# Interleaving the first two row blocks, rescheduling the xw build and its PSUM banks, and double-buffering the output rows

A Trainium2 kernel in raw Bass, reviewed for correctness before it was run.

## The reference

~~~python
import numpy as np
import jax
import jax.numpy as jnp
def _softmax(x, axis=-1):
    return jax.nn.softmax(x, axis=axis)
def _gelu(x):
    return jax.nn.gelu(x, approximate=True)
def _silu(x):
    return jax.nn.silu(x)
def _sigmoid(x):
    return jax.nn.sigmoid(x)
def _layernorm(x, axis=-1, eps=1e-05):
    m = jnp.mean(x, axis=axis, keepdims=True)
    v = jnp.var(x, axis=axis, keepdims=True)
    return (x - m) / jnp.sqrt(v + eps)
def _scatter_add(tgt, idx, src, axis=0):
    return tgt.at[idx].add(src)
def _segment_sum(src, seg, n):
    return jax.ops.segment_sum(src, seg, n)
kernel_name = 'mk_adj_resnorm_d1_adj_r2_64b2d9'
def setup_inputs(seed: int=0):
    np.random.seed(seed)
    _w = jnp.asarray
    def _rec_inputs():
        import jax
        import jax.numpy as jnp
        _gk = jax.random.key(seed)
        x = -0.0002928 + 1 * jax.random.normal(jax.random.fold_in(_gk, 1), (8192, 256), jnp.float32)
        _a = jax.random.bernoulli(jax.random.fold_in(_gk, 2), 0.000244141, (8192, 8192))
        _a = jnp.logical_or(_a, jnp.eye(8192, dtype=bool))
        _af = _a.astype(jnp.float32)
        _af = _af * jax.random.uniform(jax.random.fold_in(_gk, 3), (8192, 8192), jnp.float32, 0.05, 1)
        adj = _af
        return (x, adj)
    x, adj = _rec_inputs()
    def _L0_gnn_setup():
        import jax, jax.numpy as jnp
        import numpy as np
        def _bin_sign(v):
            return jnp.sign(v)
        def _bin_sign_z(v):
            return jnp.maximum(jnp.sign(v), 0.0)
        key = jax.random.key(seed)
        k1, k2, k3 = jax.random.split(key, 3)
        N, D_IN, D_OUT = (4096, 256, 256)
        x = jax.random.normal(k1, (N, D_IN), dtype=jnp.float32)
        support = jax.random.uniform(k2, (N, N), dtype=jnp.float32)
        weight = jax.random.normal(k3, (D_OUT, D_IN), dtype=jnp.float32)
        return {'x': x, 'support': support, 'weight': weight}
    _L0_gnn_all = _L0_gnn_setup()
    _L0_gnn_in = {k: v for k, v in _L0_gnn_all.items() if k in ('weight',)}
    del _L0_gnn_all
    return {'x': x, 'adj': adj, 'L0_gnn_weight': _L0_gnn_in['weight']}
def reference(x, adj, L0_gnn_weight):
    import jax
    import jax.numpy as jnp
    def _L0_gnn_ref(x, support, weight):
        import jax, jax.numpy as jnp
        import numpy as np
        def _bin_sign(v):
            return jnp.sign(v)
        def _bin_sign_z(v):
            return jnp.maximum(jnp.sign(v), 0.0)
        bw = _bin_sign(weight)
        ba = _bin_sign_z(x)
        xw = ba @ bw.T
        out = support @ xw
        return jax.nn.relu(out)
    x = _layernorm(x + _L0_gnn_ref(x, adj, L0_gnn_weight), axis=-1)
    return x
_drawn_inputs = setup_inputs
def setup_inputs(seed=0):
    import zlib
    import numpy as np
    out = dict(_drawn_inputs(seed))
    spreads = {}
    factors = {}
    for name, (base, spread) in spreads.items():
        noise = np.random.default_rng([zlib.crc32(name.encode()), seed]).standard_normal(out[name].shape)
        drawn = base * np.exp(spread * noise) if base else spread * noise
        out[name] = jnp.asarray(drawn.astype(out[name].dtype))
    for name, factor in factors.items():
        out[name] = (out[name] * factor).astype(out[name].dtype)
    return out
~~~

## The kernel before

This version passed the check below.

~~~python
import concourse.bass as bass
from concourse import mybir
from contextlib import ExitStack
P = 128
Q = 32
G = P // Q
BANK = 512
def build(nc, x, adj, w, out):
    f32, f32r, bf16 = mybir.dt.float32, mybir.dt.float32r, mybir.dt.bfloat16
    ALU = mybir.AluOpType
    ACT = mybir.ActivationFunctionType
    N, D = x.shape
    MB = BANK
    NT = MB // Q
    MT = MB // P
    NBLK = N // MB
    DH = D // P
    SLOTS = 4
    CH = 8
    KC = N // CH
    KG = KC // G
    KB = KG // Q
    NCHUNK = NBLK * CH
    UK = 2
    UE = UK * MB
    UPC = KB // UK
    UB = CH * UPC
    UNITS = NBLK * UB
    RING = 6
    V_UNITS = 10
    TP = 4
    EPS = 1e-5
    GK = 4
    GROUPS = CH * KB // GK
    UPG = GK // UK
    STEP_BUFS = 2
    BACK_AT = 4
    PIECES = [(NBLK - 1, range(0, MT // 2)), (NBLK, range(MT // 2, MT))]
    kinds = ["V" if n * V_UNITS % UB < V_UNITS else "P" for n in range(UB)] * NBLK
    before = {k: [0] * (UNITS + 1) for k in "PV"}
    for n, kind in enumerate(kinds):
        for k in "PV":
            before[k][n + 1] = before[k][n] + (k == kind)
    assert "VV" not in "".join(kinds) and kinds[-1] == "P"
    def ordinal(n):
        return before[kinds[n]][n]
    X_PIECES = [(0, GK), (GK, GK)] + [(c * KB, KB) for c in range(1, CH)]
    def piece_of_group(g):
        return g if g < KB // GK else g * GK // KB + 1
    adj_v = adj.rearrange("(b t i) (c g k) -> b c g i t k", t=NT, i=Q, c=CH, g=G)
    x_turn = x.rearrange("(c g b j) d -> c g j b d", c=CH, g=G, b=KB)
    x_rows = x.rearrange("(b m p) d -> b p m d", m=MT, p=P)
    out_rows = out.rearrange("(b m p) d -> b p m d", m=MT, p=P)
    w_rows = w.rearrange("(a p) i -> p a i", p=P)
    ctx = ExitStack()
    with ctx:
        def sb(name, shape, dt):
            return ctx.enter_context(nc.sbuf_tensor(name, shape, dt))
        def sem(name):
            return ctx.enter_context(nc.semaphore(name))
        with nc.sbuf_tensor("x_sb", [P, CH * KB, D], f32) as x_sb:
            pass
        xw = sb("xw", [P, CH * KB, D], f32r)
        raw = sb("raw", [P, SLOTS, NT * KG], f32)
        turned = sb("turned", [P, TP, UE], f32)
        hi = sb("hi", [P, RING, UE], f32r)
        lo = sb("lo", [P, RING, UE], f32r)
        rows = sb("rows", [P, MT, D], f32)
        relu = sb("relu", [P, DH, MB], f32)
        ident = sb("ident", [P, P], f32)
        ident_b = sb("ident_b", [P, P], bf16)
        stats = sb("stats", [P, MT, 6], f32)
        mv = sb("mv", [P, MT, 2], f32)
        std = sb("std", [P, MT], f32)
        rstd = sb("rstd", [P, MT], f32)
        shift = sb("shift", [P, MT], f32)
        eps = sb("eps", [P, 1], f32)
        warm = sb("warm", [P, 1], f32)
        flat = [t.rearrange("p a b -> p (a b)") for t in (relu[:], rows[:])]
        cast_x = flat[0].bitcast(bf16).rearrange("p (s k d) -> p s k d", s=STEP_BUFS, k=GK)
        step_xT = flat[1].bitcast(bf16).rearrange("p (s k a n) -> p s k a n", s=2, k=GK, a=DH)
        w_sb, w_neg = (flat[1][:, i * DH * D:(i + 1) * DH * D].rearrange("p (a i) -> p a i", a=DH) for i in range(2))
        sign_w = sb("sign_w", [P, DH, D], bf16)
        sign_wT = sb("sign_wT", [P, DH, D], bf16)
        ps = ctx.enter_context(nc.psum_tensor("ps", [P, 8 * BANK], f32))
        acc = [[ps[:, (2 * h + a) * BANK:(2 * h + a + 1) * BANK] for a in range(DH)] for h in range(2)]
        back = ps[:, 6 * BANK:8 * BANK].rearrange("p (m d) -> p m d", m=MT)
        turned_v = ps[:, 4 * BANK:6 * BANK]
        ps_xw = ps[:, 2 * BANK:4 * BANK].rearrange("p (k d) -> p k d", k=GK)
        ps_xT = [ps[:, b * BANK:(b + 1) * BANK].bitcast(bf16).rearrange("p (k a n) -> p k a n", k=GK, a=DH)
                 for b in (6, 7)]
        ps_wT = ps[:, 4 * BANK:5 * BANK].bitcast(bf16)[:, 0:DH * D].rearrange("p (a d) -> p a d", a=DH)
        w_loaded = sem("w_loaded")
        x_loaded = [sem(f"x_loaded{i}") for i in range(len(X_PIECES))]
        halves_loaded = [sem(f"halves_loaded{i}") for i in range(2)]
        adj_loaded = [sem(f"adj_loaded{s}") for s in range(SLOTS)]
        rows_loaded = sem("rows_loaded")
        rows_stored = sem("rows_stored")
        zeroed = sem("zeroed")
        eps_set = sem("eps_set")
        idents_made = sem("idents_made")
        w_negs = sem("w_negs")
        signs_made = sem("signs_made")
        signs_turned = sem("signs_turned")
        signs_copied = sem("signs_copied")
        first_casts = sem("first_casts")
        casts_made = sem("casts_made")
        casts_turned = sem("casts_turned")
        steps_made = sem("steps_made")
        xw_made = sem("xw_made")
        xw_copied = sem("xw_copied")
        units_turned = sem("units_turned")
        his_made = sem("his_made")
        p_los_made = sem("p_los_made")
        v_los_made = sem("v_los_made")
        units_used = sem("units_used")
        first_halves = sem("first_halves")
        relus_made = sem("relus_made")
        relus_turned = sem("relus_turned")
        sums_made = sem("sums_made")
        stats_made = sem("stats_made")
        mvs_made = sem("mvs_made")
        stds_made = sem("stds_made")
        rstds_made = sem("rstds_made")
        shifts_made = sem("shifts_made")
        blocks_done = sem("blocks_done")
        last_piece_done = sem("last_piece_done")
        block = ctx.enter_context(nc.Block())
        LOWER, UPPER = range(0, G // 2), range(G // 2, G)
        def raw_view(ch):
            return raw[:, ch % SLOTS, :].rearrange("p (t k) -> p t k", t=NT)
        def start_chunk(eng, ch, quadrants):
            for g in quadrants:
                eng.dma_start(raw_view(ch)[g * Q:(g + 1) * Q],
                              adj_v[ch // CH, ch % CH, g]).then_inc(adj_loaded[ch % SLOTS], 16)
        def start_half(eng, i, quadrants):
            k0, k1 = i * KG // 2, (i + 1) * KG // 2
            for g in quadrants:
                eng.dma_start(raw_view(0)[g * Q:(g + 1) * Q, :, k0:k1],
                              adj_v[0, 0, g, :, :, k0:k1]).then_inc(halves_loaded[i], 16)
        def start_x(eng, i, quadrants):
            first, count = X_PIECES[i]
            c, k = first // KB, first % KB
            for g in quadrants:
                eng.dma_start(x_sb[g * Q:(g + 1) * Q, first:first + count],
                              x_turn[c, g, :, k:k + count]).then_inc(x_loaded[i], 16)
        def issue_at(ch, half):
            early = 4 + 2 * half if ch < CH else max(CH + 3 - ch, 0) + half
            return max(UPC * (ch - SLOTS + 1) + early, 0)
        def x_at(c, half):
            return max(UPC * c - 9 + 2 * half, 0)
        @block.sync
        def _(sp):
            sp.dma_start(w_sb, w_rows).then_inc(w_loaded, 16)
            for i in range(2):
                start_x(sp, i, LOWER)
                start_half(sp, i, LOWER)
            def load_chunk(ch):
                if ch >= SLOTS:
                    sp.wait_ge(units_turned, (ch - SLOTS + 1) * UPC)
                start_chunk(sp, ch, LOWER)
            def store_rows(b):
                sp.wait_ge(blocks_done, b + 1)
                sp.dma_start(out_rows[b], rows[:]).then_inc(rows_stored, 16)
            def load_rows(b):
                if b == 0:
                    sp.wait_ge(xw_made, GROUPS)
                else:
                    sp.wait_ge(rows_stored, b * 16)
                sp.dma_start(rows[:], x_rows[b]).then_inc(rows_loaded, 16)
            start_x(sp, 2, LOWER)
            load_chunk(1)
            for c in range(2, CH):
                for half in range(2):
                    sp.wait_ge(units_turned, x_at(c, half) + 1)
                    start_x(sp, c + 1, LOWER[half:half + 1])
                    sp.wait_ge(units_turned, issue_at(c, half) + 1)
                    start_chunk(sp, c, LOWER[half:half + 1])
            for b in range(1, NBLK):
                for c in range(CH):
                    load_chunk(b * CH + c)
                    if c == 2 and b >= 2:
                        store_rows(b - 2)
                    if c == 3:
                        load_rows(b - 1)
            store_rows(NBLK - 2)
            load_rows(NBLK - 1)
            for b, ms in PIECES:
                if b == NBLK - 1:
                    sp.wait_ge(blocks_done, NBLK)
                else:
                    sp.wait_ge(last_piece_done, 1)
                sp.dma_start(out_rows[NBLK - 1, :, ms[0]:ms[-1] + 1],
                             rows[:, ms[0]:ms[-1] + 1]).then_inc(rows_stored, 16)
            sp.wait_ge(rows_stored, (NBLK - 1 + len(PIECES)) * 16)
        @block.gpsimd
        def _(pool):
            pool.memset(eps[:], EPS).then_inc(eps_set, 1)
            pool.memset(ident[:], 0.0).then_inc(zeroed, 1)
            pool.memset(ident_b[:], 0.0).then_inc(zeroed, 1)
            pool.wait_ge(zeroed, 2)
            for m in (ident, ident_b):
                pool.affine_select(out=m[:], in_=m[:], compare_op=ALU.not_equal, fill=1.0, base=0,
                                   pattern=[[-1, P]], channel_multiplier=1).then_inc(idents_made, 1)
            for n in range(UNITS):
                if kinds[n] == "P":
                    pool.wait_ge(his_made, n + 1)
                    pool.tensor_tensor(lo[:, n % RING], turned[:, ordinal(n) % TP], hi[:, n % RING].bitcast(f32),
                                       ALU.subtract).then_inc(p_los_made, 1)
        @block.scalar
        def _(act):
            def cast(n):
                act.wait_ge(x_loaded[piece_of_group(n)], G * 16)
                act.wait_ge(casts_turned, n - STEP_BUFS + 1)
                act.activation(cast_x[:, n % STEP_BUFS], x_sb[:, n * GK:(n + 1) * GK],
                               ACT.Copy).then_inc(casts_made, 1)
            def copy_xw(n):
                act.wait_ge(xw_made, n + 1)
                act.activation(xw[:, n * GK:(n + 1) * GK], ps_xw, ACT.Copy).then_inc(xw_copied, 1)
            def make_hi(n):
                act.wait_ge(units_turned, n + 1)
                if n >= RING:
                    act.wait_ge(units_used, n - RING + 1)
                src = turned[:, ordinal(n) % TP] if kinds[n] == "P" else turned_v
                act.activation(hi[:, n % RING], src, ACT.Copy).then_inc(his_made, 1)
            def make_relu(b):
                act.wait_ge(first_halves, b + 1)
                if b:
                    act.wait_ge(relus_turned, b * MT)
                for a in range(DH):
                    if a == 1:
                        act.wait_ge(units_used, (b + 1) * UB)
                    act.activation(relu[:, a], acc[b % 2][a], ACT.Relu).then_inc(relus_made, 1)
            def make_std(n, ms):
                act.wait_ge(mvs_made, n + 1)
                act.activation(std[:, ms], mv[:, ms, 1], ACT.Sqrt, bias=eps[:]).then_inc(stds_made, 1)
            def normalise(n, m, last):
                act.wait_ge(shifts_made, n + 1)
                done = act.activation(rows[:, m], rows[:, m], ACT.Identity,
                                      bias=shift[:, m:m + 1], scale=rstd[:, m:m + 1])
                if last:
                    done.then_inc(blocks_done, 1)
            def ending(b, u):
                if u == RING - 1:
                    make_relu(b)
                if u == 18:
                    make_std(b, slice(0, MT))
                if 22 <= u < 22 + MT:
                    normalise(b, u - 22, u - 22 == MT - 1)
            act.wait_ge(eps_set, 1)
            act.activation(warm[:], eps[:], ACT.Copy)
            for i in range(2):
                start_x(act, i, UPPER)
                start_half(act, i, UPPER)
            start_x(act, 2, UPPER)
            start_chunk(act, 1, UPPER)
            for n in range(UNITS):
                make_hi(n)
                for c in range(2, CH):
                    for half in range(2):
                        if n == x_at(c, half):
                            start_x(act, c + 1, UPPER[half:half + 1])
                for ch in range(2, NCHUNK):
                    for half in range(2):
                        if n == issue_at(ch, half):
                            start_chunk(act, ch, UPPER[half:half + 1])
                if n < UB:
                    g = n // UPG
                    if n % UPG and g >= 1:
                        copy_xw(g)
                    if n % UPG and g + 2 < GROUPS:
                        cast(g + 2)
                else:
                    ending(n // UB - 1, n % UB)
            make_relu(NBLK - 1)
            for n, ms in PIECES:
                make_std(n, slice(ms[0], ms[-1] + 1))
            n, ms = PIECES[0]
            for m in ms:
                normalise(n, m, m == ms[-1])
        @block.vector
        def _(dve):
            dve.wait_ge(w_loaded, 16)
            dve.tensor_scalar(w_neg, w_sb, 0.0, None, ALU.is_lt).then_inc(w_negs, 1)
            dve.wait_ge(w_negs, 1)
            dve.scalar_tensor_tensor(out=sign_w[:], in0=w_sb, scalar=0.0, in1=w_neg,
                                     op0=ALU.is_gt, op1=ALU.subtract).then_inc(signs_made, 1)
            def first_cast(n):
                dve.wait_ge(x_loaded[n], G * 16)
                dve.tensor_copy(cast_x[:, n], x_sb[:, n * GK:(n + 1) * GK]).then_inc(first_casts, 1)
            def make_step(n):
                dve.wait_ge(casts_turned, n + 1)
                if n >= 2:
                    dve.wait_ge(xw_made, n - 1)
                dve.tensor_scalar(step_xT[:, n % 2], ps_xT[n % 2], 0.0, None, ALU.is_gt).then_inc(steps_made, 1)
            def turn(n):
                ch, u = n // UPC, n % UPC
                if ch == 0:
                    if u % 2 == 0:
                        dve.wait_ge(halves_loaded[u // 2], G * 16)
                elif u == 0:
                    dve.wait_ge(adj_loaded[ch % SLOTS], (ch // SLOTS + (ch % SLOTS > 0)) * G * 16)
                if kinds[n] == "P":
                    dst = turned[:, ordinal(n) % TP]
                    if ordinal(n) >= TP:
                        dve.wait_ge(p_los_made, ordinal(n) - TP + 1)
                else:
                    dst = turned_v
                    if n == 0:
                        dve.wait_ge(signs_copied, 1)
                    else:
                        dve.wait_ge(v_los_made, ordinal(n))
                src = raw[:, ch % SLOTS, :].rearrange("p (t k j) -> p k t j", t=NT, j=Q)[:, u * UK:(u + 1) * UK]
                dve.transpose(dst.rearrange("p (k t j) -> p k t j", k=UK, j=Q), src).then_inc(units_turned, 1)
            def make_lo(n):
                dve.wait_ge(his_made, n + 1)
                dve.tensor_tensor(lo[:, n % RING], turned_v[:, :],
                                  hi[:, n % RING].bitcast(f32), ALU.subtract).then_inc(v_los_made, 1)
            def add_rows(ms):
                dve.tensor_tensor(rows[:, ms], back[:, ms], rows[:, ms], ALU.add).then_inc(sums_made, 1)
            def make_stats(n, m):
                dve.wait_ge(sums_made, n + 1)
                dve.bn_stats(stats[:, m], rows[:, m]).then_inc(stats_made, 1)
            def make_mv(m):
                return dve.bn_aggr(mv[:, m], stats[:, m])
            def make_rstd(n, ms):
                dve.wait_ge(stds_made, n + 1)
                dve.reciprocal(rstd[:, ms], std[:, ms]).then_inc(rstds_made, 1)
            def make_shift(n, ms):
                dve.wait_ge(rstds_made, n + 1)
                dve.scalar_tensor_tensor(out=shift[:, ms], in0=mv[:, ms, 0], scalar=-1.0, in1=rstd[:, ms],
                                         op0=ALU.mult, op1=ALU.mult).then_inc(shifts_made, 1)
            def ending(b, u):
                whole = slice(0, MT)
                if u == 13:
                    dve.wait_ge(relus_turned, (b + 1) * MT)
                    dve.wait_ge(rows_loaded, (b + 1) * 16)
                    add_rows(whole)
                if u == 14:
                    for m in range(MT):
                        make_stats(b, m)
                if u == 15:
                    dve.wait_ge(stats_made, (b + 1) * MT)
                if u == 16:
                    for m in range(MT):
                        last = make_mv(m)
                    last.then_inc(mvs_made, 1)
                if u == 20:
                    make_rstd(b, whole)
                if u == 21:
                    make_shift(b, whole)
            first_cast(0)
            dve.wait_ge(signs_turned, 1)
            dve.tensor_copy(sign_wT[:], ps_wT).then_inc(signs_copied, 1)
            make_step(0)
            dve.wait_ge(xw_made, 1)
            dve.tensor_copy(xw[:, 0:GK], ps_xw).then_inc(xw_copied, 1)
            for n in range(UNITS):
                turn(n)
                if n == 0:
                    first_cast(1)
                if n and kinds[n - 1] == "V":
                    make_lo(n - 1)
                g = n // UPG
                if n < UB and n % UPG == 0 and g % 2:
                    make_step(g)
                if n < UB and n % UPC == UPC - 1 and g + 1 < GROUPS:
                    make_step(g + 1)
                if n >= UB:
                    ending(n // UB - 1, n % UB)
            dve.wait_ge(rows_loaded, NBLK * 16)
            for n, ms in PIECES:
                dve.wait_ge(relus_turned, (NBLK - 1) * MT + ms[-1] + 1)
                add_rows(slice(ms[0], ms[-1] + 1))
                for m in ms:
                    make_stats(n, m)
                dve.wait_ge(stats_made, (NBLK - 1) * MT + ms[-1] + 1)
                for m in ms:
                    last = make_mv(m)
                last.then_inc(mvs_made, 1)
            n, ms = PIECES[0]
            make_rstd(n, slice(ms[0], ms[-1] + 1))
            make_shift(n, slice(ms[0], ms[-1] + 1))
            n, ms = PIECES[1]
            make_rstd(n, slice(ms[0], ms[-1] + 1))
            dve.wait_ge(rstds_made, n + 1)
            for m in ms:
                last = dve.tensor_scalar(rows[:, m], rows[:, m], mv[:, m, 0:1], rstd[:, m:m + 1],
                                         ALU.subtract, ALU.mult)
            last.then_inc(last_piece_done, 1)
        @block.tensor
        def _(pe):
            pe.wait_ge(idents_made, 2)
            pe.wait_ge(signs_made, 1)
            for a in range(DH):
                for i in range(DH):
                    last = pe.transpose(ps_wT[:, i, a * P:(a + 1) * P], sign_w[:, a, i * P:(i + 1) * P], ident_b[:])
            last.then_inc(signs_turned, 1)
            def turn_step(n):
                if n < STEP_BUFS:
                    pe.wait_ge(first_casts, n + 1)
                else:
                    pe.wait_ge(casts_made, n - STEP_BUFS + 1)
                if n >= 2:
                    pe.wait_ge(steps_made, n - 1)
                for k in range(GK):
                    for i in range(DH):
                        last = pe.transpose(ps_xT[n % 2][:, k, i], cast_x[:, n % STEP_BUFS, k, i * P:(i + 1) * P],
                                            ident_b[:])
                last.then_inc(casts_turned, 1)
            def make_xw(n):
                pe.wait_ge(steps_made, n + 1)
                if n >= 1:
                    pe.wait_ge(xw_copied, n)
                for k in range(GK):
                    for i in range(DH):
                        last = pe.matmul(ps_xw[:, k], step_xT[:, n % 2, k, i], sign_wT[:, i],
                                         start=(i == 0), stop=(i == DH - 1))
                last.then_inc(xw_made, 1)
            def use_unit(n):
                b, u = n // UB, n % UB
                if b == 0 and u % UPG == 0:
                    pe.wait_ge(xw_copied, u // UPG + 1)
                if u == 0 and b >= 2:
                    pe.wait_ge(relus_made, (b - 1) * DH)
                pe.wait_ge(p_los_made if kinds[n] == "P" else v_los_made, ordinal(n) + 1)
                def product(k, a, part):
                    step = u * UK + k
                    return pe.matmul(acc[b % 2][a], xw[:, step, a * P:(a + 1) * P],
                                     part[:, n % RING, k * MB:(k + 1) * MB],
                                     start=(step == 0 and part is hi), stop=(step == CH * KB - 1 and part is lo))
                if u == UB - 1:
                    for a in range(DH):
                        for k in range(UK):
                            for part in (hi, lo):
                                last = product(k, a, part)
                        if a == 0:
                            last.then_inc(first_halves, 1)
                else:
                    for k in range(UK):
                        for a in range(DH):
                            for part in (hi, lo):
                                last = product(k, a, part)
                last.then_inc(units_used, 1)
            def turn_back(b):
                if b:
                    pe.wait_ge(sums_made, b)
                for a in range(DH):
                    pe.wait_ge(relus_made, b * DH + a + 1)
                    for m in range(MT):
                        last = pe.transpose(back[:, m, a * P:(a + 1) * P], relu[:, a, m * P:(m + 1) * P],
                                            ident[:])
                        if a == DH - 1:
                            last.then_inc(relus_turned, 1)
            turn_step(0)
            pe.wait_ge(signs_copied, 1)
            make_xw(0)
            turn_step(1)
            for n in range(UNITS):
                use_unit(n)
                if n < UB and n % UPG == 0:
                    g = n // UPG
                    if g + 1 < GROUPS:
                        make_xw(g + 1)
                    if g + 2 < GROUPS:
                        turn_step(g + 2)
                if n >= UB and n % UB == BACK_AT:
                    turn_back(n // UB - 1)
            turn_back(NBLK - 1)
_INS = ['x', 'adj', 'L0_gnn_weight']
_OUTS = [((8192, 256), 'float32')]
def kernel(**inputs):
    import numpy as _np
    import concourse.bacc as _bacc
    from concourse import mybir as _mybir
    from concourse.bass_utils import run_bass_kernel_spmd as _run
    nc = _bacc.Bacc("TRN2", target_bir_lowering=False, num_devices=1)
    arrays, args = {}, []
    for name in _INS:
        a = _np.ascontiguousarray(inputs[name])
        arrays[f"in_{name}_dram"] = a
        args.append(nc.dram_tensor(f"in_{name}_dram", a.shape, _mybir.dt.from_np(a.dtype), kind="ExternalInput").ap())
    for i, (shape, dtype) in enumerate(_OUTS):
        dt = _mybir.dt.from_np(_np.dtype(dtype))
        args.append(nc.dram_tensor(f"out_{i}_dram", shape, dt, kind="ExternalOutput").ap())
    build(nc, *args)
    r = _run(nc, [arrays], core_ids=[0])
    got = tuple(r.results[0][f"out_{i}_dram"] for i in range(len(_OUTS)))
    return got[0]
~~~

## The change

The change runs blocks 0 and 1 chunk by chunk in alternation through `ORDER`, so each group of `xw` is needed at half the former rate while it is still being built. `ps_xw` moves to banks 6 and 7, because `acc[1]` is now live from the start. The `TURN_AT` and `MAKE_AT` tables place the cast, transpose, step and product of each group. A second `rows` buffer and the `WORK` offsets let the endings of blocks 0 and 1 follow each other ten units apart.

~~~diff
--- before.py
+++ after.py
@@ -35,8 +35,12 @@
     UPG = GK // UK
     STEP_BUFS = 2
     BACK_AT = 4
     PIECES = [(NBLK - 1, range(0, MT // 2)), (NBLK, range(MT // 2, MT))]
+    ORDER = [(b, c) for c in range(CH) for b in range(2)] + [(b, c) for b in range(2, NBLK) for c in range(CH)]
+    PAIR = 2 * UB
+    END = [max(n for n in range(UNITS) if ORDER[n // UPC][0] == b) + 1 for b in range(NBLK)]
+    WORK = [END[0], END[0] + 10] + END[2:]
     kinds = ["V" if n * V_UNITS % UB < V_UNITS else "P" for n in range(UB)] * NBLK
     before = {k: [0] * (UNITS + 1) for k in "PV"}
     for n, kind in enumerate(kinds):
         for k in "PV":
@@ -44,8 +48,16 @@
     assert "VV" not in "".join(kinds) and kinds[-1] == "P"
     def ordinal(n):
         return before[kinds[n]][n]
     X_PIECES = [(0, GK), (GK, GK)] + [(c * KB, KB) for c in range(1, CH)]
+    TURN_AT, MAKE_AT, NEED_AT = {}, {1: 0}, {}
+    for g in range(GROUPS):
+        NEED_AT[g] = 2 * UPC * (g // UPG) + g % UPG * UPG
+        if g >= 2:
+            TURN_AT[g] = NEED_AT[g] - (6 if g % 2 == 0 else 4)
+            MAKE_AT[g] = NEED_AT[g] - (4 if g % 2 == 0 else 2)
+    TURN_AT.update({2: 5, 3: 7})
+    MAKE_AT.update({2: 6, 3: 8})
     def piece_of_group(g):
         return g if g < KB // GK else g * GK // KB + 1
     adj_v = adj.rearrange("(b t i) (c g k) -> b c g i t k", t=NT, i=Q, c=CH, g=G)
     x_turn = x.rearrange("(c g b j) d -> c g j b d", c=CH, g=G, b=KB)
@@ -64,9 +76,9 @@
         raw = sb("raw", [P, SLOTS, NT * KG], f32)
         turned = sb("turned", [P, TP, UE], f32)
         hi = sb("hi", [P, RING, UE], f32r)
         lo = sb("lo", [P, RING, UE], f32r)
-        rows = sb("rows", [P, MT, D], f32)
+        rows = [sb(f"rows{i}", [P, MT, D], f32) for i in range(2)]
         relu = sb("relu", [P, DH, MB], f32)
         ident = sb("ident", [P, P], f32)
         ident_b = sb("ident_b", [P, P], bf16)
         stats = sb("stats", [P, MT, 6], f32)
@@ -75,9 +87,9 @@
         rstd = sb("rstd", [P, MT], f32)
         shift = sb("shift", [P, MT], f32)
         eps = sb("eps", [P, 1], f32)
         warm = sb("warm", [P, 1], f32)
-        flat = [t.rearrange("p a b -> p (a b)") for t in (relu[:], rows[:])]
+        flat = [t.rearrange("p a b -> p (a b)") for t in (relu[:], rows[0][:])]
         cast_x = flat[0].bitcast(bf16).rearrange("p (s k d) -> p s k d", s=STEP_BUFS, k=GK)
         step_xT = flat[1].bitcast(bf16).rearrange("p (s k a n) -> p s k a n", s=2, k=GK, a=DH)
         w_sb, w_neg = (flat[1][:, i * DH * D:(i + 1) * DH * D].rearrange("p (a i) -> p a i", a=DH) for i in range(2))
         sign_w = sb("sign_w", [P, DH, D], bf16)
@@ -85,11 +97,11 @@
         ps = ctx.enter_context(nc.psum_tensor("ps", [P, 8 * BANK], f32))
         acc = [[ps[:, (2 * h + a) * BANK:(2 * h + a + 1) * BANK] for a in range(DH)] for h in range(2)]
         back = ps[:, 6 * BANK:8 * BANK].rearrange("p (m d) -> p m d", m=MT)
         turned_v = ps[:, 4 * BANK:6 * BANK]
-        ps_xw = ps[:, 2 * BANK:4 * BANK].rearrange("p (k d) -> p k d", k=GK)
-        ps_xT = [ps[:, b * BANK:(b + 1) * BANK].bitcast(bf16).rearrange("p (k a n) -> p k a n", k=GK, a=DH)
-                 for b in (6, 7)]
+        ps_xw = ps[:, 6 * BANK:8 * BANK].rearrange("p (k d) -> p k d", k=GK)
+        ps_xT = [ps[:, (2 if g == 1 else 6) * BANK:(3 if g == 1 else 7) * BANK].bitcast(bf16)
+                 .rearrange("p (k a n) -> p k a n", k=GK, a=DH) for g in range(GROUPS)]
         ps_wT = ps[:, 4 * BANK:5 * BANK].bitcast(bf16)[:, 0:DH * D].rearrange("p (a d) -> p a d", a=DH)
         w_loaded = sem("w_loaded")
         x_loaded = [sem(f"x_loaded{i}") for i in range(len(X_PIECES))]
         halves_loaded = [sem(f"halves_loaded{i}") for i in range(2)]
@@ -102,9 +114,10 @@
         w_negs = sem("w_negs")
         signs_made = sem("signs_made")
         signs_turned = sem("signs_turned")
         signs_copied = sem("signs_copied")
-        first_casts = sem("first_casts")
+        first_cast = sem("first_cast")
+        second_cast = sem("second_cast")
         casts_made = sem("casts_made")
         casts_turned = sem("casts_turned")
         steps_made = sem("steps_made")
         xw_made = sem("xw_made")
@@ -126,14 +139,16 @@
         blocks_done = sem("blocks_done")
         last_piece_done = sem("last_piece_done")
         block = ctx.enter_context(nc.Block())
         LOWER, UPPER = range(0, G // 2), range(G // 2, G)
+        def rows_of(b):
+            return rows[(min(b, NBLK - 1) + 1) % 2]
         def raw_view(ch):
             return raw[:, ch % SLOTS, :].rearrange("p (t k) -> p t k", t=NT)
         def start_chunk(eng, ch, quadrants):
             for g in quadrants:
                 eng.dma_start(raw_view(ch)[g * Q:(g + 1) * Q],
-                              adj_v[ch // CH, ch % CH, g]).then_inc(adj_loaded[ch % SLOTS], 16)
+                              adj_v[ORDER[ch][0], ORDER[ch][1], g]).then_inc(adj_loaded[ch % SLOTS], 16)
         def start_half(eng, i, quadrants):
             k0, k1 = i * KG // 2, (i + 1) * KG // 2
             for g in quadrants:
                 eng.dma_start(raw_view(0)[g * Q:(g + 1) * Q, :, k0:k1],
@@ -144,55 +159,63 @@
             for g in quadrants:
                 eng.dma_start(x_sb[g * Q:(g + 1) * Q, first:first + count],
                               x_turn[c, g, :, k:k + count]).then_inc(x_loaded[i], 16)
         def issue_at(ch, half):
-            early = 4 + 2 * half if ch < CH else max(CH + 3 - ch, 0) + half
-            return max(UPC * (ch - SLOTS + 1) + early, 0)
+            early = UPC + 1 + half if ch < 2 * CH else max(2 * CH + 3 - ch, 0) + half
+            return UPC * (ch - SLOTS + 1) + early
         def x_at(c, half):
-            return max(UPC * c - 9 + 2 * half, 0)
+            return 2 * UPC * (c - 1) - 5 + half if c > 1 else 0
+        def starts_at(n):
+            return any(n in (issue_at(ch, half), x_at(min(ch, CH - 1), half))
+                       for ch in range(1, 2 * CH) for half in range(2) if ch > 1 or n == 0)
+        def start_due(eng, n, side):
+            if n == 0:
+                start_chunk(eng, 1, side[1:2])
+            for c in range(1, CH):
+                for half in range(2):
+                    if n == x_at(c, half):
+                        start_x(eng, c + 1, side[half:half + 1])
+            for ch in range(2, 2 * CH):
+                for half in range(2):
+                    if n == issue_at(ch, half):
+                        start_chunk(eng, ch, side[half:half + 1])
         @block.sync
         def _(sp):
             sp.dma_start(w_sb, w_rows).then_inc(w_loaded, 16)
             for i in range(2):
                 start_x(sp, i, LOWER)
                 start_half(sp, i, LOWER)
-            def load_chunk(ch):
-                if ch >= SLOTS:
-                    sp.wait_ge(units_turned, (ch - SLOTS + 1) * UPC)
-                start_chunk(sp, ch, LOWER)
             def store_rows(b):
                 sp.wait_ge(blocks_done, b + 1)
-                sp.dma_start(out_rows[b], rows[:]).then_inc(rows_stored, 16)
+                sp.dma_start(out_rows[b], rows_of(b)[:]).then_inc(rows_stored, 16)
             def load_rows(b):
-                if b == 0:
+                if b == 1:
                     sp.wait_ge(xw_made, GROUPS)
-                else:
-                    sp.wait_ge(rows_stored, b * 16)
-                sp.dma_start(rows[:], x_rows[b]).then_inc(rows_loaded, 16)
-            start_x(sp, 2, LOWER)
-            load_chunk(1)
-            for c in range(2, CH):
-                for half in range(2):
-                    sp.wait_ge(units_turned, x_at(c, half) + 1)
-                    start_x(sp, c + 1, LOWER[half:half + 1])
-                    sp.wait_ge(units_turned, issue_at(c, half) + 1)
-                    start_chunk(sp, c, LOWER[half:half + 1])
-            for b in range(1, NBLK):
-                for c in range(CH):
-                    load_chunk(b * CH + c)
-                    if c == 2 and b >= 2:
-                        store_rows(b - 2)
-                    if c == 3:
-                        load_rows(b - 1)
+                elif b >= 2:
+                    sp.wait_ge(rows_stored, (b - 1) * 16)
+                sp.dma_start(rows_of(b)[:], x_rows[b]).then_inc(rows_loaded, 16)
+            start_chunk(sp, 1, LOWER[0:1])
+            for n in range(PAIR):
+                if starts_at(n):
+                    sp.wait_ge(units_turned, n + 1)
+                    start_due(sp, n, LOWER)
+            load_rows(0)
+            for ch in range(2 * CH, NCHUNK):
+                sp.wait_ge(units_turned, (ch - SLOTS + 1) * UPC)
+                start_chunk(sp, ch, LOWER)
+                for b in range(NBLK):
+                    if b < NBLK - 1 and ch == -(-(WORK[b] + 26) // UPC) + SLOTS - 1:
+                        store_rows(b)
+                    if b == 1 and ch == 2 * CH + 3 or b >= 2 and ch == max(b * CH + 7, 27):
+                        load_rows(b)
             store_rows(NBLK - 2)
-            load_rows(NBLK - 1)
             for b, ms in PIECES:
                 if b == NBLK - 1:
                     sp.wait_ge(blocks_done, NBLK)
                 else:
                     sp.wait_ge(last_piece_done, 1)
                 sp.dma_start(out_rows[NBLK - 1, :, ms[0]:ms[-1] + 1],
-                             rows[:, ms[0]:ms[-1] + 1]).then_inc(rows_stored, 16)
+                             rows_of(b)[:, ms[0]:ms[-1] + 1]).then_inc(rows_stored, 16)
             sp.wait_ge(rows_stored, (NBLK - 1 + len(PIECES)) * 16)
         @block.gpsimd
         def _(pool):
             pool.memset(eps[:], EPS).then_inc(eps_set, 1)
@@ -201,8 +224,10 @@
             pool.wait_ge(zeroed, 2)
             for m in (ident, ident_b):
                 pool.affine_select(out=m[:], in_=m[:], compare_op=ALU.not_equal, fill=1.0, base=0,
                                    pattern=[[-1, P]], channel_multiplier=1).then_inc(idents_made, 1)
+            pool.wait_ge(x_loaded[1], G * 16)
+            pool.tensor_copy(cast_x[:, 1], x_sb[:, GK:2 * GK]).then_inc(second_cast, 1)
             for n in range(UNITS):
                 if kinds[n] == "P":
                     pool.wait_ge(his_made, n + 1)
                     pool.tensor_tensor(lo[:, n % RING], turned[:, ordinal(n) % TP], hi[:, n % RING].bitcast(f32),
@@ -228,16 +253,16 @@
                 if b:
                     act.wait_ge(relus_turned, b * MT)
                 for a in range(DH):
                     if a == 1:
-                        act.wait_ge(units_used, (b + 1) * UB)
+                        act.wait_ge(units_used, END[b])
                     act.activation(relu[:, a], acc[b % 2][a], ACT.Relu).then_inc(relus_made, 1)
             def make_std(n, ms):
                 act.wait_ge(mvs_made, n + 1)
                 act.activation(std[:, ms], mv[:, ms, 1], ACT.Sqrt, bias=eps[:]).then_inc(stds_made, 1)
             def normalise(n, m, last):
                 act.wait_ge(shifts_made, n + 1)
-                done = act.activation(rows[:, m], rows[:, m], ACT.Identity,
+                done = act.activation(rows_of(n)[:, m], rows_of(n)[:, m], ACT.Identity,
                                       bias=shift[:, m:m + 1], scale=rstd[:, m:m + 1])
                 if last:
                     done.then_inc(blocks_done, 1)
             def ending(b, u):
@@ -251,28 +276,23 @@
             act.activation(warm[:], eps[:], ACT.Copy)
             for i in range(2):
                 start_x(act, i, UPPER)
                 start_half(act, i, UPPER)
-            start_x(act, 2, UPPER)
-            start_chunk(act, 1, UPPER)
+            start_chunk(act, 1, UPPER[0:1])
             for n in range(UNITS):
                 make_hi(n)
-                for c in range(2, CH):
-                    for half in range(2):
-                        if n == x_at(c, half):
-                            start_x(act, c + 1, UPPER[half:half + 1])
-                for ch in range(2, NCHUNK):
+                for g in range(GROUPS):
+                    if n == (0 if g == 0 else MAKE_AT[g] + 2 if g % 2 else MAKE_AT[g] + 3):
+                        copy_xw(g)
+                    if g >= 2 and n == TURN_AT[g] + 1:
+                        cast(g)
+                start_due(act, n, UPPER)
+                for ch in range(2 * CH, NCHUNK):
                     for half in range(2):
                         if n == issue_at(ch, half):
                             start_chunk(act, ch, UPPER[half:half + 1])
-                if n < UB:
-                    g = n // UPG
-                    if n % UPG and g >= 1:
-                        copy_xw(g)
-                    if n % UPG and g + 2 < GROUPS:
-                        cast(g + 2)
-                else:
-                    ending(n // UB - 1, n % UB)
+                for b in range(NBLK - 1):
+                    ending(b, n - WORK[b])
             make_relu(NBLK - 1)
             for n, ms in PIECES:
                 make_std(n, slice(ms[0], ms[-1] + 1))
             n, ms = PIECES[0]
@@ -284,16 +304,13 @@
             dve.tensor_scalar(w_neg, w_sb, 0.0, None, ALU.is_lt).then_inc(w_negs, 1)
             dve.wait_ge(w_negs, 1)
             dve.scalar_tensor_tensor(out=sign_w[:], in0=w_sb, scalar=0.0, in1=w_neg,
                                      op0=ALU.is_gt, op1=ALU.subtract).then_inc(signs_made, 1)
-            def first_cast(n):
-                dve.wait_ge(x_loaded[n], G * 16)
-                dve.tensor_copy(cast_x[:, n], x_sb[:, n * GK:(n + 1) * GK]).then_inc(first_casts, 1)
             def make_step(n):
                 dve.wait_ge(casts_turned, n + 1)
                 if n >= 2:
                     dve.wait_ge(xw_made, n - 1)
-                dve.tensor_scalar(step_xT[:, n % 2], ps_xT[n % 2], 0.0, None, ALU.is_gt).then_inc(steps_made, 1)
+                dve.tensor_scalar(step_xT[:, n % 2], ps_xT[n], 0.0, None, ALU.is_gt).then_inc(steps_made, 1)
             def turn(n):
                 ch, u = n // UPC, n % UPC
                 if ch == 0:
                     if u % 2 == 0:
@@ -315,13 +332,13 @@
             def make_lo(n):
                 dve.wait_ge(his_made, n + 1)
                 dve.tensor_tensor(lo[:, n % RING], turned_v[:, :],
                                   hi[:, n % RING].bitcast(f32), ALU.subtract).then_inc(v_los_made, 1)
-            def add_rows(ms):
-                dve.tensor_tensor(rows[:, ms], back[:, ms], rows[:, ms], ALU.add).then_inc(sums_made, 1)
+            def add_rows(b, ms):
+                dve.tensor_tensor(rows_of(b)[:, ms], back[:, ms], rows_of(b)[:, ms], ALU.add).then_inc(sums_made, 1)
             def make_stats(n, m):
                 dve.wait_ge(sums_made, n + 1)
-                dve.bn_stats(stats[:, m], rows[:, m]).then_inc(stats_made, 1)
+                dve.bn_stats(stats[:, m], rows_of(n)[:, m]).then_inc(stats_made, 1)
             def make_mv(m):
                 return dve.bn_aggr(mv[:, m], stats[:, m])
             def make_rstd(n, ms):
                 dve.wait_ge(stds_made, n + 1)
@@ -334,9 +351,9 @@
                 whole = slice(0, MT)
                 if u == 13:
                     dve.wait_ge(relus_turned, (b + 1) * MT)
                     dve.wait_ge(rows_loaded, (b + 1) * 16)
-                    add_rows(whole)
+                    add_rows(b, whole)
                 if u == 14:
                     for m in range(MT):
                         make_stats(b, m)
                 if u == 15:
@@ -348,31 +365,26 @@
                 if u == 20:
                     make_rstd(b, whole)
                 if u == 21:
                     make_shift(b, whole)
-            first_cast(0)
+            dve.wait_ge(x_loaded[0], G * 16)
+            dve.tensor_copy(cast_x[:, 0], x_sb[:, 0:GK]).then_inc(first_cast, 1)
             dve.wait_ge(signs_turned, 1)
             dve.tensor_copy(sign_wT[:], ps_wT).then_inc(signs_copied, 1)
             make_step(0)
-            dve.wait_ge(xw_made, 1)
-            dve.tensor_copy(xw[:, 0:GK], ps_xw).then_inc(xw_copied, 1)
             for n in range(UNITS):
                 turn(n)
-                if n == 0:
-                    first_cast(1)
                 if n and kinds[n - 1] == "V":
                     make_lo(n - 1)
-                g = n // UPG
-                if n < UB and n % UPG == 0 and g % 2:
-                    make_step(g)
-                if n < UB and n % UPC == UPC - 1 and g + 1 < GROUPS:
-                    make_step(g + 1)
-                if n >= UB:
-                    ending(n // UB - 1, n % UB)
+                for g in range(1, GROUPS):
+                    if n == (1 if g == 1 else TURN_AT[g] + 2 if g <= 3 else TURN_AT[g] + 3):
+                        make_step(g)
+                for b in range(NBLK - 1):
+                    ending(b, n - WORK[b])
             dve.wait_ge(rows_loaded, NBLK * 16)
             for n, ms in PIECES:
                 dve.wait_ge(relus_turned, (NBLK - 1) * MT + ms[-1] + 1)
-                add_rows(slice(ms[0], ms[-1] + 1))
+                add_rows(n, slice(ms[0], ms[-1] + 1))
                 for m in ms:
                     make_stats(n, m)
                 dve.wait_ge(stats_made, (NBLK - 1) * MT + ms[-1] + 1)
                 for m in ms:
@@ -384,9 +396,9 @@
             n, ms = PIECES[1]
             make_rstd(n, slice(ms[0], ms[-1] + 1))
             dve.wait_ge(rstds_made, n + 1)
             for m in ms:
-                last = dve.tensor_scalar(rows[:, m], rows[:, m], mv[:, m, 0:1], rstd[:, m:m + 1],
+                last = dve.tensor_scalar(rows_of(n)[:, m], rows_of(n)[:, m], mv[:, m, 0:1], rstd[:, m:m + 1],
                                          ALU.subtract, ALU.mult)
             last.then_inc(last_piece_done, 1)
         @block.tensor
         def _(pe):
@@ -396,17 +408,18 @@
                 for i in range(DH):
                     last = pe.transpose(ps_wT[:, i, a * P:(a + 1) * P], sign_w[:, a, i * P:(i + 1) * P], ident_b[:])
             last.then_inc(signs_turned, 1)
             def turn_step(n):
-                if n < STEP_BUFS:
-                    pe.wait_ge(first_casts, n + 1)
+                if n == 0:
+                    pe.wait_ge(first_cast, 1)
+                elif n == 1:
+                    pe.wait_ge(second_cast, 1)
                 else:
                     pe.wait_ge(casts_made, n - STEP_BUFS + 1)
-                if n >= 2:
-                    pe.wait_ge(steps_made, n - 1)
+                    pe.wait_ge(xw_copied, n)
                 for k in range(GK):
                     for i in range(DH):
-                        last = pe.transpose(ps_xT[n % 2][:, k, i], cast_x[:, n % STEP_BUFS, k, i * P:(i + 1) * P],
+                        last = pe.transpose(ps_xT[n][:, k, i], cast_x[:, n % STEP_BUFS, k, i * P:(i + 1) * P],
                                             ident_b[:])
                 last.then_inc(casts_turned, 1)
             def make_xw(n):
                 pe.wait_ge(steps_made, n + 1)
@@ -417,9 +430,10 @@
                         last = pe.matmul(ps_xw[:, k], step_xT[:, n % 2, k, i], sign_wT[:, i],
                                          start=(i == 0), stop=(i == DH - 1))
                 last.then_inc(xw_made, 1)
             def use_unit(n):
-                b, u = n // UB, n % UB
+                b, c = ORDER[n // UPC]
+                u = c * UPC + n % UPC
                 if b == 0 and u % UPG == 0:
                     pe.wait_ge(xw_copied, u // UPG + 1)
                 if u == 0 and b >= 2:
                     pe.wait_ge(relus_made, (b - 1) * DH)
@@ -457,16 +471,16 @@
             make_xw(0)
             turn_step(1)
             for n in range(UNITS):
                 use_unit(n)
-                if n < UB and n % UPG == 0:
-                    g = n // UPG
-                    if g + 1 < GROUPS:
-                        make_xw(g + 1)
-                    if g + 2 < GROUPS:
-                        turn_step(g + 2)
-                if n >= UB and n % UB == BACK_AT:
-                    turn_back(n // UB - 1)
+                for g in range(1, GROUPS):
+                    if n == MAKE_AT[g]:
+                        make_xw(g)
+                    if g >= 2 and n == TURN_AT[g]:
+                        turn_step(g)
+                for b in range(NBLK - 1):
+                    if n == WORK[b] + BACK_AT:
+                        turn_back(b)
             turn_back(NBLK - 1)
 _INS = ['x', 'adj', 'L0_gnn_weight']
 _OUTS = [((8192, 256), 'float32')]
 def kernel(**inputs):
~~~

## The check

The check is the build for the chip, then a run in the instruction-level simulator with its race detector on. The run must end, and the outputs must be finite and agree with the reference within bounds. The ways it can end:

A. it passes
B. a data race: two accesses to the same memory (SBUF, PSUM or DRAM) that nothing orders, a PSUM bank conflict among them
C. a semaphore race: a wait that different increments can meet, or an increment or clear that is not ordered with a wait and can change what the wait sees
D. deadlock or hang: instructions wait on each other for ever, whether the build finds the cycle, the simulator stops, or the run times out
E. NaN or inf turns up in an output or on the way
F. wrong values: finite, but they differ from the reference by more than the check allows
G. a read of memory that was never written or still holds another tile's data, or an access out of bounds
H. the build refuses the kernel: no space, an operand or instruction that the hardware rules do not allow, or a check of the builder such as low-precision accumulation
I. the chip stops the program with an error

## The review, before the run

Constants: UPC=4, UB=32, UNITS=512, GROUPS=16, END[0]=60, END[1]=64, WORK=[60, 70, 96, 128, ...].

**PSUM.** `turn_step(g)` writes bank 6 after `pe.wait_ge(xw_copied, n)`, so `ps_xw` of the previous group has been evacuated. `make_xw(g)` waits for `steps_made`, so DVE has finished reading `ps_xT`. Group 1 uses bank 2. Its reader finishes before `make_xw(1)` at n=0, and `acc[1]` first starts at n=4. `back` takes banks 6 and 7 at n=64, after PE waited for all 16 copies at n=58. Safe.

**Deadlock in the xw pipeline.** PE `turn_step(3)` at n=7 needs `copy_xw(2)`, which is at ACT n=9. That needs `turn(9)` and `units_used`>=4, and PE has already reached 8. `make_xw(3)` at PE n=8 needs the DVE step at n=9, after `turn_step(3)`. For later groups PE waits for ACT or DVE one unit ahead, within RING=6. `use_unit(64)` needs `relus_made`>=2 from ACT n=65, which needs only `units_used`>=60. No cycle.

**adj and x loads.** Each piece or chunk gets four quadrant DMAs, 64 increments. Chunk 1 is split between the early `LOWER[0:1]`/`UPPER[0:1]` and `side[1:2]` at n=0. Slot reuse needs `units_turned`>=4(ch-3), and `issue_at` gives at least that. A slot's semaphore gets its next 64 only after its previous wait. Safe.

**Aliases.** `cast_x` over `relu` is closed by `first_halves`, after PE's last `turn_step` at n=54. `step_xT` over `rows[0]` is closed by `xw_made`>=16 before `load_rows(1)`. `xw` over `x_sb` runs group by group in order. The Pool and DVE casts have separate semaphores.

**Small statistics buffers.** Block 1 writes `mv`, `std`, `rstd` and `shift` ten units after block 0. `stds_made`, `mvs_made`, `stats_made` and ACT program order keep each reuse behind its readers.

**Space.** The second `rows` adds 4 KiB, for about 207 KiB per partition. That is tight against roughly 208 KiB usable, but it fits.

**`rows_loaded`.** This is the place that deserves the least trust. Previously `load_rows(b)` waited for every earlier store, so only one row load was ever outstanding. Now `load_rows(0)` is issued after the PAIR loop, once `units_turned`>=55, with no wait. `load_rows(1)` follows at ch=19, after `units_turned`>=64 and `xw_made`>=16.

Neither of those waits says that load 0 has landed. DVE first consumes load 0 at n=WORK[0]+13=73, with `dve.wait_ge(rows_loaded, (b + 1) * 16)`, a threshold of 16. By then both loads can be in flight on one semaphore, 32 increments in total, and either load's increments can supply the 16.

The Trainium skill's DMA page says that two in-flight DMAs sharing a semaphore can satisfy the earlier wait early, and that one issuing queue does not make completions FIFO. `add_rows(0, ...)` could then read `rows[1]` before load 0 finishes. Nothing between SP's two issues closes this.

**`rows_stored`.** The same shape appears again. `store_rows(0)` falls at ch=25 and `store_rows(1)` at ch=27. In that same trip `load_rows(2)` waits `rows_stored`>=(2-1)*16=16 with both stores outstanding, then overwrites `rows[1]`, which store 0 reads. From b=3 on, store b-1 is issued after load b (store 2 at ch=34, load 3 at ch=31), so the threshold equals all stores issued.

In simulated time load 0 very likely lands first, so values would be right. The fault is in the ordering, which a happens-before detector should report as an ambiguous semaphore wait. The main escape is a detector that treats one queue's DMAs as completing in order.

**Numerics.** Products, hi/lo split and accumulation order within each block are unchanged.

Chances: A 24%, B 9%, C 59%, D 2%, E 1%, F 1%, G 1%, H 3%, I 0%.

Forecast: C

## The result

The version failed with a semaphore race.

~~~text
SemaphoreRace: SP (I-190) waits for semaphore $117 rows_stored >= 16, which can be met by SP (I-180) (incremented it to 16) and also by SP (I-188) (incremented it to 32): on hardware the wait may pass after either.
~~~

## The repair

A later version passed the same check. Against the failing version:

~~~diff
--- before.py
+++ after.py
@@ -205,7 +205,7 @@
                 for b in range(NBLK):
                     if b < NBLK - 1 and ch == -(-(WORK[b] + 26) // UPC) + SLOTS - 1:
                         store_rows(b)
-                    if b == 1 and ch == 2 * CH + 3 or b >= 2 and ch == max(b * CH + 7, 27):
+                    if b == 1 and ch == 2 * CH + 3 or b >= 2 and ch == max(b * CH + 7, 3 * CH + 2):
                         load_rows(b)
             store_rows(NBLK - 2)
             for b, ms in PIECES:
~~~

## Why

The fault is where `load_rows(2)` falls among the stores on SP. It comes from two lines of the new chunk loop.

- The stores are placed by `if b < NBLK - 1 and ch == -(-(WORK[b] + 26) // UPC) + SLOTS - 1:`. With `UPC` = 4, `SLOTS` = 4 and `WORK` = [60, 70, 96, ...], store 0 falls at ch = 22 + 3 = 25. Store 1 falls at ch = 24 + 3 = 27.
- The loads from block 2 on are placed by `b >= 2 and ch == max(b * CH + 7, 27)`. For b = 2 this is max(23, 27) = 27.

At ch = 27 the inner `for b in range(NBLK):` reaches b = 1 before b = 2. SP therefore issues `store_rows(1)` and then enters `load_rows(2)`, which runs `sp.wait_ge(rows_stored, (b - 1) * 16)`, a wait for 16.

`rows_of(0)` and `rows_of(2)` are both `rows[1]`, so this wait is meant for store 0. Two stores that both add 16 to `rows_stored` have been issued by then, and nothing has waited for the first. A count of 16 does not say which of them supplied it.

The message fits. 16 is the threshold of `load_rows(2)` alone. The only increments to 16 and 32 are those of stores 0 and 1, named as I-180 and I-188. In the old code there was one `rows` buffer, and each load waited for every store issued so far, so no such choice existed.

The repair changes one constant: `27` becomes `3 * CH + 2`, which is 26. `load_rows(2)` now runs at ch = 26, after store 0 (ch = 25) and before SP reaches store 1 (ch = 27). When the wait for 16 runs, only store 0 has been issued, and SP cannot issue store 1 until that wait has passed. This cures the ambiguity and does not merely hide it. For b >= 3 the first argument of `max` is 31 or more, so those loads stay where they were. Each of them already falls before the next store: load 3 at 31 with store 2 at 34, load 4 at 39 with store 3 at 42.

The repair leaves `rows_loaded` alone, although loads 0 and 1 can be in flight there together. The repaired version passed, so that place is not what failed. The evidence does not show why the checker accepts it.

One candidate lies in DVE's own order. Before its wait at n = 73, DVE has waited in `turn` for chunks 16 to 18. SP issued the lower quadrants of those chunks after load 0 and before load 1. Whether the checker counts such queue order is not shown. Nor is it shown whether any value would have come out wrong.

## On a chip

Possibly, though probably rarely. The Trainium skill's page "DMA: Bandwidth & Descriptors" says that two DMAs in flight on one semaphore can fill the earlier wait between them, so load 2 could be issued while part of store 0 still reads `rows[1]`. Store 0 is issued two chunks ahead, and engine order may protect the bytes further; no chip run is shown.

## The review in hindsight

The letter was right. The review worked out the reported place with exact numbers: `store_rows(0)` at ch = 25, `store_rows(1)` at ch = 27, and in "that same trip" `load_rows(2)` waiting for 16 "with both stores outstanding". It also saw why b = 3 and later are clean, which is what the one-constant repair relies on.

Its ranking was off. It named `rows_loaded` as the place deserving the least trust and expected a report there. That code is the same in the repaired version, which passed.

The likely weak step is the use made of "Nothing between SP's two issues closes this". It looked only at the issuing engine and left out what the waiting engine had already seen. Before n = 73 DVE has passed the waits in `turn` at n = 64, 68 and 72 for chunks 16, 17 and 18. Their lower quadrants SP issued after load 0.

By the Trainium skill's account in "DMA: Bandwidth & Descriptors", a semaphore write lands after every earlier write from the same SDMA engine. If those chunk loads use all the engines that load 0 uses, load 0 had already landed. `rows_stored` has no such cover: at ch = 27 SP has waited for `units_turned` >= 96 and, in `store_rows(1)`, for `blocks_done` >= 2, and both reach only chunk 23, issued before store 0.

## What to carry to other kernels

When one buffer becomes two, a wait that meant "every transfer issued so far" often becomes "all but the newest". List the issuing engine's program order and check that no later increment of that semaphore has been issued when the wait runs, unless the waiter's or the issuer's earlier waits already cover the transfer meant; otherwise move the wait ahead of that issue, wait for every transfer issued so far, or give each buffer its own semaphore. Work out computed loop positions with numbers, including a tie within one trip, where the order of the inner statements decides. Trace the waiter's earlier waits as well as the issuer's before calling a shared semaphore ambiguous; a wait on a later DMA says nothing about an SDMA engine which that DMA did not use.
